# Reordered prologue: id broadcast through SBUF, row index and label mask on GpSimd, pair 1 peeled on ScalarE and VectorE

A Trainium2 kernel in raw Bass, reviewed for correctness before it was run.

## The reference

~~~python
import numpy as np
import jax
import jax.numpy as jnp
def _softmax(x, axis=-1):
    return jax.nn.softmax(x, axis=axis)
def _gelu(x):
    return jax.nn.gelu(x, approximate=True)
def _silu(x):
    return jax.nn.silu(x)
def _sigmoid(x):
    return jax.nn.sigmoid(x)
def _layernorm(x, axis=-1, eps=1e-05):
    m = jnp.mean(x, axis=axis, keepdims=True)
    v = jnp.var(x, axis=axis, keepdims=True)
    return (x - m) / jnp.sqrt(v + eps)
def _scatter_add(tgt, idx, src, axis=0):
    return tgt.at[idx].add(src)
def _segment_sum(src, seg, n):
    return jax.ops.segment_sum(src, seg, n)
kernel_name = 'mk_cond_resid_d2_seqx_r8_f5f0dd'
def setup_inputs(seed: int=0):
    np.random.seed(seed)
    _w = jnp.asarray
    def _rec_inputs():
        import jax
        import jax.numpy as jnp
        _rk = jax.random.key(seed)
        x = -7.109e-05 + 0.9999 * jax.random.normal(jax.random.fold_in(_rk, 1), (64, 32, 512), jnp.float32)
        _lenS = 32 - jax.random.randint(jax.random.fold_in(_rk, 7), (64,), 0, max(1, 32 // 4) + 1, jnp.int32)
        _lenS2 = 32 - jax.random.randint(jax.random.fold_in(_rk, 8), (64,), 0, max(1, 32 // 4) + 1, jnp.int32)
        itok_B_0_15 = jax.random.randint(jax.random.fold_in(_rk, 11), (64,), 0, 16, jnp.int32)
        itok_B_0_2 = jax.random.randint(jax.random.fold_in(_rk, 12), (64,), 0, 3, jnp.int32)
        return (x, itok_B_0_15, itok_B_0_2)
    x, itok_B_0_15, itok_B_0_2 = _rec_inputs()
    def _L0_cond_setup():
        import jax, jax.numpy as jnp
        import numpy as np
        NUM_CONDITIONS = 16
        IN_CH = 32
        OUT_CH = 32
        B = 64
        T = 512
        key = jax.random.key(seed)
        k_x, k_w, k_c = jax.random.split(key, 3)
        x = jax.random.normal(k_x, (B, IN_CH, T), dtype=jnp.float32)
        bound = float(np.sqrt(6.0 / IN_CH))
        weights = jax.random.uniform(k_w, (NUM_CONDITIONS, IN_CH, OUT_CH), dtype=jnp.float32, minval=-bound, maxval=bound)
        condition = jax.random.randint(k_c, (B,), 0, NUM_CONDITIONS, dtype=jnp.int64)
        return {'x': x, 'weights': weights, 'condition': condition}
    _L0_cond_all = _L0_cond_setup()
    _L0_cond_in = {k: v for k, v in _L0_cond_all.items() if k in ('weights',)}
    del _L0_cond_all
    def _L1_cond_setup():
        import jax, jax.numpy as jnp
        import numpy as np
        B, S, D_IN, D_OUT = (4, 256, 512, 512)
        R, NUM_LABELERS = (32, 5)
        LORA_SCALING = 16 / 32
        key = jax.random.key(seed)
        k1, k2, k3, k4, k5 = jax.random.split(key, 5)
        x = jax.random.normal(k1, (B, S, D_IN), dtype=jnp.float32)
        labeler_index = jax.random.randint(k2, (B,), 0, NUM_LABELERS, dtype=jnp.int64)
        W = jax.random.normal(k3, (D_OUT, D_IN), dtype=jnp.float32) * 0.02
        lora_A = jax.random.normal(k4, (NUM_LABELERS, D_IN, R), dtype=jnp.float32) * 0.02
        lora_B_w = jax.random.normal(k5, (D_OUT, R), dtype=jnp.float32) * 0.02
        return {'x': x, 'labeler_index': labeler_index, 'W': W, 'lora_A': lora_A, 'lora_B_w': lora_B_w}
    _L1_cond_all = _L1_cond_setup()
    _L1_cond_in = {k: v for k, v in _L1_cond_all.items() if k in ('W', 'lora_A', 'lora_B_w')}
    del _L1_cond_all
    return {'x': x, 'itok_B_0_15': itok_B_0_15, 'itok_B_0_2': itok_B_0_2, 'L0_cond_weights': _L0_cond_in['weights'], 'L1_cond_W': _L1_cond_in['W'], 'L1_cond_lora_A': _L1_cond_in['lora_A'], 'L1_cond_lora_B_w': _L1_cond_in['lora_B_w']}
def reference(x, itok_B_0_15, itok_B_0_2, L0_cond_weights, L1_cond_W, L1_cond_lora_A, L1_cond_lora_B_w):
    import jax
    import jax.numpy as jnp
    def _L0_cond_ref(x, weights, condition):
        import jax, jax.numpy as jnp
        import numpy as np
        NUM_CONDITIONS = 16
        IN_CH = 32
        OUT_CH = 32
        B = 64
        T = 512
        W = weights[condition]
        return jnp.einsum('bct,bcd->bdt', x, W)
    def _L1_cond_ref(x, labeler_index, W, lora_A, lora_B_w):
        import jax, jax.numpy as jnp
        import numpy as np
        B, S, D_IN, D_OUT = (4, 256, 512, 512)
        R, NUM_LABELERS = (32, 5)
        LORA_SCALING = 16 / 32
        base = jnp.einsum('bsi,oi->bso', x, W)
        labelers_A = lora_A[labeler_index]
        low = jnp.einsum('bsi,bir->bsr', x, labelers_A)
        delta = jnp.einsum('bsr,or->bso', low, lora_B_w) * LORA_SCALING
        return base + delta
    x = x + _L0_cond_ref(x, L0_cond_weights, itok_B_0_15)
    x = x + _L1_cond_ref(x, itok_B_0_2, L1_cond_W, L1_cond_lora_A, L1_cond_lora_B_w)
    return x
_drawn_inputs = setup_inputs
def setup_inputs(seed=0):
    import zlib
    import numpy as np
    out = dict(_drawn_inputs(seed))
    spreads = {}
    factors = {}
    for name, (base, spread) in spreads.items():
        noise = np.random.default_rng([zlib.crc32(name.encode()), seed]).standard_normal(out[name].shape)
        drawn = base * np.exp(spread * noise) if base else spread * noise
        out[name] = jnp.asarray(drawn.astype(out[name].dtype))
    for name, factor in factors.items():
        out[name] = (out[name] * factor).astype(out[name].dtype)
    return out
~~~

## The kernel before

This version passed the check below.

~~~python
from contextlib import ExitStack
import concourse.bass as bass
from concourse import mybir
F32 = mybir.dt.float32
F32R = mybir.dt.float32r
I32 = mybir.dt.int32
ALU = mybir.AluOpType
COPY = mybir.ActivationFunctionType.Copy
P = 128
def conditioned_lora_kernel(nc, x, cond, label, W0, W, A, Bw, out):
    B, S, T = x.shape
    NL, _, R = A.shape
    O = W.shape[0]
    BT = P // S
    TILES = B // BT
    PAIRS = TILES // 2
    C = T // P
    OC = O // P
    Q = P // R
    ROWS = 2 * P
    WARM = 5
    H = O // 2
    W_ORDER = (1, 0, 3, 2)
    LOOPS = PAIRS // 2 - 1
    assert S == R == 32 and NL == Q + 1 and T == O == 512
    J = T // Q
    assert J == P and C == J // R and C == Q
    x_pair = x.rearrange("(k b) s (q j) -> k q s b j", b=2 * BT, q=Q)
    x_tile = x.rearrange("(k b) s t -> k (b s) t", b=BT)
    A_cols = A.rearrange("l (p c) r -> p l (c r)", c=C)
    out_pair = out.rearrange("(k u b) s t -> k (b s) u t", u=2, b=BT)
    out_tile = out.rearrange("(k b) s t -> k (b s) t", b=BT)
    W0_rows = W0.rearrange("n c d -> (n c) d")
    with ExitStack() as ctx:
        def sb(name, shape, dt=F32):
            return ctx.enter_context(nc.sbuf_tensor(name, shape, dt))
        def ps(name, shape):
            return ctx.enter_context(nc.psum_tensor(name, shape, F32))
        def sem(name):
            return ctx.enter_context(nc.semaphore(name))
        warm = sb("warm", [P, P])
        ident = sb("ident", [P, P])
        fold_id = sb("fold_id", [P, R])
        fold_parts = sb("fold_parts", [P, 2, 2, 2, R])
        fold_to = sb("fold_to", [P, 2, 2, 2, R], F32R)
        block = sb("block", [P, BT])
        p_num = sb("p_num", [P, 1])
        group = sb("group", [P, 1])
        row_of = sb("row_of", [P, 1])
        ids_i = sb("ids_i", [1, 2, B], I32)
        ids_f = sb("ids_f", [1, 2, B])
        w0_row = sb("w0_row", [P, TILES], I32)
        keep = sb("keep", [P, B])
        w_sb = sb("w_sb", [P, OC, T])
        a_sb = sb("a_sb", [P, NL, C, R])
        bw_sb = sb("bw_sb", [P, OC, R])
        a_rep = sb("a_rep", [P, C, 2, 2, R], F32R)
        bw_rep = sb("bw_rep", [P, OC, 2, 2, R], F32R)
        a_stack = sb("a_stack", [P, T], F32R)
        b_stack = sb("b_stack", [P, O], F32R)
        a_diff = sb("a_diff", [P, C, Q, R])
        ad_hi = sb("ad_hi", [P, C, Q, R], F32R)
        ad_lo = sb("ad_lo", [P, C, Q, R], F32R)
        m_hi = sb("m_hi", [P, C, O], F32R)
        m_lo = sb("m_lo", [P, C, O], F32R)
        w0_sel = sb("w0_sel", [P, TILES, S])
        x_rows = sb("x_rows", [P, 2, T])
        x_sb = sb("x_sb", [P, 2, 2, BT, J])
        xt = sb("xt", [P, 2, C, P])
        xt_hi = sb("xt_hi", [P, 2, C, ROWS], F32R)
        xt_lo = sb("xt_lo", [P, 2, C, ROWS], F32R)
        mix = sb("mix", [P, 2, 2, S])
        diag = sb("diag", [P, 2, 2, BT, S])
        diag_hi = sb("diag_hi", [P, 2, 2, BT, S], F32R)
        diag_lo = sb("diag_lo", [P, 2, 2, BT, S], F32R)
        u_hi = sb("u_hi", [P, 2, O], F32R)
        u_lo = sb("u_lo", [P, 2, O], F32R)
        kept = sb("kept", [P, ROWS])
        kept_hi = sb("kept_hi", [P, ROWS], F32R)
        kept_lo = sb("kept_lo", [P, ROWS], F32R)
        low_stack = sb("low_stack", [P, ROWS], F32R)
        y_sb = sb("y_sb", [P, TILES, O])
        p_u = [ps(f"p_u{i}", [P, O]) for i in range(4)]
        p_y = [ps(f"p_y{i}", [P, O]) for i in range(2)]
        p_low = ps("p_low", [P, O])
        p_fold = ps("p_fold", [P, O])
        s_cond_in = sem("s_cond_in")
        s_label_in = sem("s_label_in")
        s_bw_in = sem("s_bw_in")
        s_a0_in = sem("s_a0_in")
        s_a_in = sem("s_a_in")
        s_w_in = [sem(f"s_w_in{i}") for i in range(OC)]
        s_rows_in = [sem(f"s_rows_in{i}") for i in range(2)]
        s_x_in = [sem(f"s_x_in{i}") for i in range(2)]
        s_w0_in = [sem(f"s_w0_in{i}") for i in range(2)]
        s_y_out = sem("s_y_out")
        s_warm = sem("s_warm")
        s_pool = sem("s_pool")
        s_dve = sem("s_dve")
        s_group = sem("s_group")
        s_ids = sem("s_ids")
        s_ids_all = sem("s_ids_all")
        s_w0_row = sem("s_w0_row")
        s_diag = sem("s_diag")
        s_diag_right = sem("s_diag_right")
        s_adiff = sem("s_adiff")
        s_adhi = sem("s_adhi")
        s_adlo = sem("s_adlo")
        s_rep = sem("s_rep")
        s_bT = sem("s_bT")
        s_aT = sem("s_aT")
        s_b_stack = sem("s_b_stack")
        s_a_stack = sem("s_a_stack")
        s_rows_t = sem("s_rows_t")
        s_m = sem("s_m")
        s_mhi = sem("s_mhi")
        s_mlo = sem("s_mlo")
        s_xt = sem("s_xt")
        s_xhi = sem("s_xhi")
        s_xlo = sem("s_xlo")
        s_diag32 = sem("s_diag32")
        s_diaghi = sem("s_diaghi")
        s_diaglo = sem("s_diaglo")
        s_low = sem("s_low")
        s_kept = sem("s_kept")
        s_kepthi = sem("s_kepthi")
        s_keptlo = sem("s_keptlo")
        s_fold = sem("s_fold")
        s_stack = sem("s_stack")
        s_u = sem("s_u")
        s_uhi = sem("s_uhi")
        s_ulo = sem("s_ulo")
        s_y = sem("s_y")
        s_y_copied = sem("s_y_copied")
        s_last = sem("s_last")
        left, right = slice(0, H), slice(H, O)
        halves = (left, right)
        blk = ctx.enter_context(nc.Block())
        @blk.sync
        def _(sp):
            def load(p, slot):
                for q in range(Q):
                    sp.dma_start(x_sb[R * q:R * (q + 1), slot].rearrange("s u b j -> s (u b) j"),
                                 x_pair[p, q]).then_inc(s_x_in[slot], 16)
            def store(p):
                sp.wait_ge(s_y_copied, 2 * p + 2)
                sp.dma_start(out_pair[p], y_sb[:, bass.ds(2 * p, 2)]).then_inc(s_y_out, 16)
            sp.dma_start(bw_sb[:], Bw.rearrange("(o p) r -> p o r", p=P)).then_inc(s_bw_in, 16)
            sp.dma_start(w_sb[:, 0], W[0:P, :]).then_inc(s_w_in[0], 16)
            sp.dma_start(x_rows[:, 0], x_tile[0]).then_inc(s_rows_in[0], 16)
            sp.dma_start(ids_i[:, 0], cond.unsqueeze(0)).then_inc(s_cond_in, 16)
            sp.dma_start(ids_i[:, 1], label.unsqueeze(0)).then_inc(s_label_in, 16)
            sp.dma_start(w_sb[:, 2], W[2 * P:3 * P, :]).then_inc(s_w_in[2], 16)
            sp.dma_start(x_rows[:, 1], x_tile[1]).then_inc(s_rows_in[1], 16)
            sp.dma_start(a_sb[:, 1:NL].rearrange("p l c r -> p l (c r)"), A_cols[:, 1:NL]).then_inc(s_a_in, 16)
            load(1, 1)
            load(2, 0)
            with sp.Fori(0, LOOPS - 1) as g:
                for slot in (1, 0):
                    sp.wait_ge(s_xt, 2 * (2 * g + 2 - slot))
                    load(2 * g + 4 - slot, slot)
                    store(2 * g + 1 - slot)
            sp.wait_ge(s_xt, 2 * (PAIRS - 3))
            load(PAIRS - 1, 1)
            store(PAIRS - 4)
            store(PAIRS - 3)
            store(PAIRS - 2)
            sp.wait_ge(s_y_copied, TILES - 1)
            sp.dma_start(out_tile[TILES - 2], y_sb[:, TILES - 2]).then_inc(s_y_out, 16)
            sp.wait_ge(s_last, 2)
            sp.dma_start(out_tile[TILES - 1], y_sb[:, TILES - 1]).then_inc(s_y_out, 16)
            sp.wait_ge(s_y_out, 16 * (PAIRS + 1))
        @blk.gpsimd
        def _(pool):
            nc.gpsimd.iota(p_num[:], pattern=[[0, 1]], base=0, channel_multiplier=1,
                           allow_small_or_imprecise_dtypes=True).then_inc(s_pool, 1)
            pool.wait_ge(s_pool, 1)
            nc.gpsimd.memset(ident[:], 0.0).then_inc(s_pool, 1)
            pool.wait_ge(s_pool, 2)
            nc.gpsimd.affine_select(out=ident[:], in_=ident[:], compare_op=ALU.not_equal, fill=1.0, base=0,
                                    pattern=[[-1, P]], channel_multiplier=1).then_inc(s_pool, 1)
            pool.wait_ge(s_pool, 3)
            nc.gpsimd.memset(fold_id[:], 0.0).then_inc(s_pool, 1)
            for j in range(Q):
                pool.wait_ge(s_pool, 4 + j)
                nc.gpsimd.affine_select(out=fold_id[:], in_=fold_id[:], compare_op=ALU.not_equal, fill=1.0,
                                        base=-R * j, pattern=[[-1, R]], channel_multiplier=1).then_inc(s_pool, 1)
            for o in W_ORDER[2:]:
                pool.wait_ge(s_w_in[o], 16)
                w_diag = w_sb[:, o, P * o:P * (o + 1)]
                nc.gpsimd.tensor_tensor(w_diag, w_diag, ident[:], ALU.add).then_inc(s_diag_right, 1)
            def gather(t):
                nc.gpsimd.indirect_dma_start(
                    out=w0_sel[:, t, :], out_offset=None, in_=W0_rows,
                    in_offset=bass.IndirectOffsetOnAxis(ap=w0_row[:, t:t + 1], axis=0),
                ).then_inc(s_w0_in[t // 2 % 2], 16)
            pool.wait_ge(s_a0_in, 16)
            pool.wait_ge(s_a_in, 16)
            nc.gpsimd.tensor_tensor(a_diff[:], a_sb[:, 1:NL].rearrange("p l c r -> p c l r"),
                                    a_sb[:, 0].unsqueeze(2).broadcast_to([P, C, Q, R]),
                                    ALU.subtract).then_inc(s_adiff, 1)
            pool.wait_ge(s_w0_row, BT)
            gather(0)
            gather(1)
            pool.wait_ge(s_adiff, 1)
            pool.wait_ge(s_adhi, 1)
            nc.gpsimd.tensor_tensor(ad_lo[:], a_diff[:], ad_hi[:].bitcast(F32), ALU.subtract).then_inc(s_adlo, 1)
            for p in range(1, PAIRS):
                if p >= 2:
                    pool.wait_ge(s_diag32, p - 1)
                gather(2 * p)
                gather(2 * p + 1)
        @blk.scalar
        def _(act):
            act.dma_start(a_sb[:, 0].rearrange("p c r -> p (c r)"), A_cols[:, 0]).then_inc(s_a0_in, 16)
            act.dma_start(w_sb[:, 1], W[P:2 * P, :]).then_inc(s_w_in[1], 16)
            act.dma_start(w_sb[:, 3], W[3 * P:4 * P, :]).then_inc(s_w_in[3], 16)
            def split_rows(u, bank):
                act.wait_ge(s_rows_t, u + 1)
                nc.scalar.activation(xt_hi[:, 0, :, P * u:P * (u + 1)],
                                     bank[:].rearrange("p (c r) -> p c r", c=C), COPY).then_inc(s_xhi, 1)
            def split_x(t, slot, u):
                act.wait_ge(s_xt, t - 1)
                nc.scalar.activation(xt_hi[:, slot, :, P * u:P * (u + 1)], xt[:, u], COPY).then_inc(s_xhi, 1)
            def split_u(n, u, bank, cols=slice(0, O)):
                act.wait_ge(s_u, n + 1)
                nc.scalar.activation(u_hi[:, u, cols], bank[:, cols], COPY).then_inc(s_uhi, 1)
            def copy_y(t, bank):
                act.wait_ge(s_y, t + 1)
                nc.scalar.activation(y_sb[:, bass.ds(t, 1)], bank[:].unsqueeze(1), COPY).then_inc(s_y_copied, 1)
            def split_m(half, b):
                act.wait_ge(s_m, 2 * half + b + 1)
                nc.scalar.activation(m_hi[:, 2 * b:2 * b + 2, halves[half]],
                                     p_u[2 * half + b][:].rearrange("p (c o) -> p c o", c=2), COPY).then_inc(s_mhi, 1)
            act.wait_ge(s_bT, 1)
            nc.scalar.activation(b_stack[:], p_y[0][:], COPY, scale=0.5).then_inc(s_b_stack, 1)
            act.wait_ge(s_aT, 1)
            nc.scalar.activation(a_stack[:], p_y[1][:], COPY).then_inc(s_a_stack, 1)
            split_m(0, 0)
            split_m(0, 1)
            split_rows(0, p_low)
            split_rows(1, p_fold)
            split_m(1, 0)
            split_m(1, 1)
            act.wait_ge(s_adiff, 1)
            nc.scalar.activation(ad_hi[:], a_diff[:], COPY).then_inc(s_adhi, 1)
            def hi_kept(p):
                act.wait_ge(s_kept, p + 1)
                nc.scalar.activation(kept_hi[:], kept[:], COPY).then_inc(s_kepthi, 1)
            def stack_low(p):
                act.wait_ge(s_fold, p + 1)
                nc.scalar.activation(low_stack[:], p_fold[:, 0:ROWS], COPY).then_inc(s_stack, 1)
            def hi_diag(p, slot):
                act.wait_ge(s_diag32, p + 1)
                nc.scalar.activation(diag_hi[:, slot], diag[:, slot], COPY).then_inc(s_diaghi, 1)
            split_x(2, 1, 0)
            split_x(3, 1, 1)
            hi_diag(0, 0)
            hi_kept(0)
            stack_low(0)
            split_u(0, 0, p_y[0])
            split_u(1, 1, p_y[1])
            def pair(p, slot, y_banks=p_y, last=False):
                hi_kept(p)
                copy_y(2 * p - 2, y_banks[0])
                if not last:
                    split_x(2 * p + 2, 1 - slot, 0)
                copy_y(2 * p - 1, y_banks[1])
                stack_low(p)
                if not last:
                    split_x(2 * p + 3, 1 - slot, 1)
                hi_diag(p, slot)
                if not last:
                    split_u(2 * p, 0, p_u[2 * slot])
                    split_u(2 * p + 1, 1, p_u[2 * slot + 1])
            pair(1, 1, y_banks=p_u[0:2])
            with act.Fori(0, LOOPS - 1) as g:
                for slot in (0, 1):
                    pair(2 * g + 2 + slot, slot)
            pair(PAIRS - 2, 0)
            pair(PAIRS - 1, 1, last=True)
            split_u(TILES - 2, 1, p_u[3], left)
            split_u(TILES - 1, 0, p_u[2])
            split_u(TILES, 1, p_u[0], right)
            copy_y(TILES - 2, p_y[0])
        @blk.vector
        def _(dve):
            chain = [0]
            def then_wait(ins):
                chain[0] += 1
                ins.then_inc(s_dve, 1)
                dve.wait_ge(s_dve, chain[0])
            def transpose_x(slot, u):
                nc.vector.transpose(xt[:, u].rearrange("p c (b s) -> p c b s", s=S),
                                    x_sb[:, slot, u].rearrange("p b (i c) -> p c b i", c=C)).then_inc(s_xt, 1)
            def split_rows(u, bank):
                dve.wait_ge(s_xhi, u + 1)
                cols = slice(P * u, P * (u + 1))
                nc.vector.tensor_tensor(xt_lo[:, 0, :, cols], bank[:].rearrange("p (c r) -> p c r", c=C),
                                        xt_hi[:, 0, :, cols].bitcast(F32), ALU.subtract).then_inc(s_xlo, 1)
            def split_x(t, slot, u):
                dve.wait_ge(s_xhi, t + 1)
                cols = slice(P * u, P * (u + 1))
                nc.vector.tensor_tensor(xt_lo[:, slot, :, cols], xt[:, u], xt_hi[:, slot, :, cols].bitcast(F32),
                                        ALU.subtract).then_inc(s_xlo, 1)
            def split_u(n, u, bank, cols=slice(0, O)):
                dve.wait_ge(s_uhi, n + 1)
                nc.vector.tensor_tensor(u_lo[:, u, cols], bank[:, cols], u_hi[:, u, cols].bitcast(F32),
                                        ALU.subtract).then_inc(s_ulo, 1)
            def keep_low(p):
                dve.wait_ge(s_low, p + 1)
                labels = keep[:, bass.ds(2 * BT * p, 2 * BT)].unsqueeze(2).broadcast_to([P, 2 * BT, S])
                nc.vector.tensor_tensor(kept[:].rearrange("p (b s) -> p b s", s=S),
                                        p_low[:, 0:ROWS].rearrange("p (b s) -> p b s", s=S),
                                        labels, ALU.mult).then_inc(s_kept, 1)
            def split_low(p):
                dve.wait_ge(s_kepthi, p + 1)
                nc.vector.tensor_tensor(kept_lo[:], kept[:], kept_hi[:].bitcast(F32),
                                        ALU.subtract).then_inc(s_keptlo, 1)
            nc.vector.memset(warm[:], 1.0).then_inc(s_warm, 1)
            for j in range(BT):
                nc.vector.memset(group[R * j:R * (j + 1)], float(j)).then_inc(s_group, 1)
            nc.vector.memset(block[:], 0.0).then_inc(s_group, 1)
            nc.vector.memset(fold_parts[:], 0.0).then_inc(s_group, 1)
            dve.wait_ge(s_group, BT + 2)
            for j in range(BT):
                nc.vector.memset(block[R * j:R * (j + 1), j:j + 1], 1.0).then_inc(s_group, 1)
            dve.wait_ge(s_pool, 1)
            then_wait(nc.vector.scalar_tensor_tensor(row_of[:], group[:], -float(R), p_num[:], ALU.mult, ALU.add))
            dve.wait_ge(s_bw_in, 16)
            bw_two = bw_sb[:].unsqueeze(2).broadcast_to([P, OC, 2, R])
            nc.vector.tensor_copy(bw_rep[:, :, 0], bw_two).then_inc(s_rep, 1)
            dve.wait_ge(s_rep, 1)
            nc.vector.tensor_tensor(bw_rep[:, :, 1], bw_two, bw_rep[:, :, 0].bitcast(F32),
                                    ALU.subtract).then_inc(s_rep, 1)
            dve.wait_ge(s_a0_in, 16)
            a_two = a_sb[:, 0].unsqueeze(2).broadcast_to([P, C, 2, R])
            nc.vector.tensor_copy(a_rep[:, :, :, 0], a_two).then_inc(s_rep, 1)
            dve.wait_ge(s_rep, 3)
            nc.vector.tensor_tensor(a_rep[:, :, :, 1], a_two, a_rep[:, :, :, 0].bitcast(F32),
                                    ALU.subtract).then_inc(s_rep, 1)
            dve.wait_ge(s_pool, 4 + Q)
            for part in range(2):
                nc.vector.tensor_copy(fold_parts[:, part, :, part],
                                      fold_id[:].unsqueeze(1).broadcast_to([P, 2, R])).then_inc(s_group, 1)
            dve.wait_ge(s_group, 2 * BT + 4)
            nc.vector.tensor_copy(fold_to[:], fold_parts[:]).then_inc(s_group, 1)
            for o in W_ORDER[:2]:
                dve.wait_ge(s_w_in[o], 16)
                w_diag = w_sb[:, o, P * o:P * (o + 1)]
                nc.vector.tensor_tensor(w_diag, w_diag, ident[:], ALU.add).then_inc(s_diag, 1)
            dve.wait_ge(s_cond_in, 16)
            dve.wait_ge(s_label_in, 16)
            nc.vector.tensor_copy(ids_f[:], ids_i[:]).then_inc(s_ids, 1)
            dve.wait_ge(s_ids_all, 1)
            cond_v = p_fold[:, 0:B].rearrange("p (k b) -> p b k", b=BT)
            for j in range(BT):
                quad = slice(R * j, R * (j + 1))
                nc.vector.tensor_scalar(w0_row[quad], cond_v[quad, j], float(S), row_of[quad, 0:1],
                                        ALU.mult, ALU.add).then_inc(s_w0_row, 1)
            nc.vector.tensor_scalar(keep[:], p_fold[:, B:2 * B], -1.0, group[:, 0:1], ALU.add,
                                    ALU.is_equal).then_inc(s_group, 1)
            def split_m(half, b):
                dve.wait_ge(s_mhi, 2 * half + b + 1)
                two, cols = slice(2 * b, 2 * b + 2), halves[half]
                nc.vector.tensor_tensor(m_lo[:, two, cols], p_u[2 * half + b][:].rearrange("p (c o) -> p c o", c=2),
                                        m_hi[:, two, cols].bitcast(F32), ALU.subtract).then_inc(s_mlo, 1)
            split_m(0, 0)
            split_m(0, 1)
            split_rows(0, p_low)
            split_rows(1, p_fold)
            split_m(1, 0)
            split_m(1, 1)
            def spread(p, slot, used):
                dve.wait_ge(s_w0_in[slot], 32 * used)
                nc.vector.tensor_tensor(mix[:, slot], w0_sel[:, bass.ds(2 * p, 2)],
                                        fold_id[:].unsqueeze(1).broadcast_to([P, 2, S]), ALU.add).then_inc(s_dve, 1)
                dve.wait_ge(s_dve, before_pairs + p + 1)
                nc.vector.tensor_tensor(diag[:, slot], mix[:, slot].unsqueeze(2).broadcast_to([P, 2, BT, S]),
                                        block[:].unsqueeze(1).unsqueeze(3).broadcast_to([P, 2, BT, S]),
                                        ALU.mult).then_inc(s_diag32, 1)
            def split_diag(p, slot):
                dve.wait_ge(s_diaghi, p + 1)
                nc.vector.tensor_tensor(diag_lo[:, slot], diag[:, slot], diag_hi[:, slot].bitcast(F32),
                                        ALU.subtract).then_inc(s_diaglo, 1)
            before_pairs = chain[0]
            dve.wait_ge(s_x_in[1], 16 * Q)
            transpose_x(1, 0)
            transpose_x(1, 1)
            split_x(2, 1, 0)
            split_x(3, 1, 1)
            spread(0, 0, used=1)
            dve.wait_ge(s_group, 2 * BT + 6)
            keep_low(0)
            split_low(0)
            split_diag(0, 0)
            split_u(0, 0, p_y[0])
            split_u(1, 1, p_y[1])
            def pair(p, slot, used, landed, last=False):
                keep_low(p)
                if not last:
                    dve.wait_ge(s_x_in[1 - slot], 16 * Q * landed)
                    transpose_x(1 - slot, 0)
                split_low(p)
                if not last:
                    transpose_x(1 - slot, 1)
                    split_x(2 * p + 2, 1 - slot, 0)
                spread(p, slot, used)
                if not last:
                    split_x(2 * p + 3, 1 - slot, 1)
                split_diag(p, slot)
                if not last:
                    split_u(2 * p, 0, p_u[2 * slot])
                    split_u(2 * p + 1, 1, p_u[2 * slot + 1])
            with dve.Fori(0, LOOPS) as g:
                for slot in (1, 0):
                    pair(2 * g + 2 - slot, slot, used=g + 2 - slot, landed=g + 2 - slot)
            pair(PAIRS - 1, 1, used=PAIRS // 2, landed=None, last=True)
            split_u(TILES - 2, 1, p_u[3], left)
            split_u(TILES - 1, 0, p_u[2])
            split_u(TILES, 1, p_u[0], right)
            for i, (bank, cols) in enumerate(((p_y[1], left), (p_u[1], right))):
                dve.wait_ge(s_y, TILES + i)
                nc.vector.tensor_copy(y_sb[:, TILES - 1, cols], bank[:, cols]).then_inc(s_last, 1)
        @blk.tensor
        def _(pe):
            mm = nc.tensor.matmul
            def low_pair(slot, waits=False):
                for c in range(C):
                    mm(p_low[:, 0:ROWS], ad_hi[:, c], xt_hi[:, slot, c], start=(c == 0), stop=False)
                    mm(p_low[:, 0:ROWS], ad_hi[:, c], xt_lo[:, slot, c], start=False, stop=False)
                if waits:
                    pe.wait_ge(s_adlo, 1)
                for c in range(C):
                    last = mm(p_low[:, 0:ROWS], ad_lo[:, c], xt_hi[:, slot, c], start=False, stop=(c == C - 1))
                last.then_inc(s_low, 1)
            def main_tile(bank, slot, u, cols=slice(0, O), half=None):
                to = bank[:, cols]
                rows = slice(P * u, P * (u + 1))
                for c in range(C):
                    if half is not None:
                        pe.wait_ge(s_mlo, 2 * half + c // 2 + 1)
                    mm(to, xt_hi[:, slot, c, rows], m_hi[:, c, cols], start=(c == 0 and half != 1), stop=False)
                    mm(to, xt_hi[:, slot, c, rows], m_lo[:, c, cols], start=False, stop=False)
                    mm(to, xt_lo[:, slot, c, rows], m_hi[:, c, cols], start=False, stop=False)
            def fold_pair():
                mm(p_fold[:, 0:ROWS], fold_to[:, 0], kept_hi[:], start=True, stop=False)
                mm(p_fold[:, 0:ROWS], fold_to[:, 1], kept_lo[:], start=False, stop=True).then_inc(s_fold, 1)
            def delta_tile(bank, u, cols=slice(0, O)):
                mm(bank[:, cols], low_stack[:, P * u:P * (u + 1)], b_stack[:, cols],
                   start=False, stop=True).then_inc(s_u, 1)
            def mix_tile(n, slot, u, to, cols=slice(0, O)):
                pe.wait_ge(s_uhi, n + 1)
                mm(to[:, cols], diag_hi[:, slot, u], u_hi[:, u, cols], start=True, stop=False)
                mm(to[:, cols], diag_lo[:, slot, u], u_hi[:, u, cols], start=False, stop=False)
                pe.wait_ge(s_ulo, n + 1)
                mm(to[:, cols], diag_hi[:, slot, u], u_lo[:, u, cols], start=False, stop=True).then_inc(s_y, 1)
            def transpose_w(k):
                half, o = k // 2, W_ORDER[k]
                rows_t = w_sb[:, o].rearrange("p (t c) -> p c t", c=C)
                for c in range(C):
                    at = H * (c % 2) + P * (o % 2)
                    mm(p_u[2 * half + c // 2][:, at:at + P], rows_t[:, c], ident[:],
                       start=(k % 2 == 0 and c % 2 == 0), stop=False, is_transpose=True)
            def lora_half(half):
                for c in range(C):
                    last = mm(p_u[2 * half + c // 2][:, H * (c % 2):H * (c % 2 + 1)], a_stack[:, P * c:P * (c + 1)],
                              b_stack[:, halves[half]], start=False, stop=(c % 2 == 1))
                    if c % 2 == 1:
                        last.then_inc(s_m, 1)
            def transpose_rows(u, bank):
                pe.wait_ge(s_rows_in[u], 16)
                rows_t = x_rows[:, u].rearrange("p (t c) -> p c t", c=C)
                for c in range(C):
                    last = mm(bank[:, P * c:P * (c + 1)], rows_t[:, c], ident[:], start=(c == 0), stop=(c == C - 1),
                              is_transpose=True)
                last.then_inc(s_rows_t, 1)
            pe.wait_ge(s_warm, 1)
            for i in range(WARM):
                mm(p_low[:, 0:P], warm[:], warm[:], start=True, stop=True)
            def transpose_groups(bank, source):
                for c in range(C):
                    last = mm(bank[:, P * c:P * (c + 1)], source[:, c].bitcast(F32), ident[:], start=(c == 0),
                              stop=(c == C - 1), is_transpose=True)
                return last
            def spread_ids():
                pe.wait_ge(s_ids, 1)
                mm(p_fold[:, 0:2 * B], warm[0:1, :], ids_f[:].rearrange("p u b -> p (u b)"), start=True,
                   stop=True).then_inc(s_ids_all, 1)
            pe.wait_ge(s_pool, 3)
            pe.wait_ge(s_rep, 2)
            transpose_groups(p_y[0], bw_rep).then_inc(s_bT, 1)
            pe.wait_ge(s_rep, 4)
            transpose_groups(p_y[1], a_rep).then_inc(s_aT, 1)
            pe.wait_ge(s_diag, 1)
            transpose_w(0)
            pe.wait_ge(s_diag, 2)
            transpose_w(1)
            spread_ids()
            pe.wait_ge(s_b_stack, 1)
            pe.wait_ge(s_a_stack, 1)
            lora_half(0)
            transpose_rows(0, p_low)
            pe.wait_ge(s_diag_right, 1)
            transpose_w(2)
            pe.wait_ge(s_diag_right, 2)
            transpose_w(3)
            lora_half(1)
            pe.wait_ge(s_w0_row, BT)
            pe.wait_ge(s_group, 2 * BT + 6)
            transpose_rows(1, p_fold)
            pe.wait_ge(s_xlo, 1)
            main_tile(p_y[0], 0, 0, left, half=0)
            pe.wait_ge(s_xlo, 2)
            main_tile(p_y[1], 0, 1, left, half=0)
            main_tile(p_y[0], 0, 0, right, half=1)
            pe.wait_ge(s_adhi, 1)
            low_pair(0, waits=True)
            main_tile(p_y[1], 0, 1, right, half=1)
            pe.wait_ge(s_keptlo, 1)
            fold_pair()
            pe.wait_ge(s_xlo, 4)
            low_pair(1)
            pe.wait_ge(s_stack, 1)
            delta_tile(p_y[0], 0)
            delta_tile(p_y[1], 1)
            main_tile(p_u[2], 1, 0)
            pe.wait_ge(s_diaglo, 1)
            mix_tile(0, 0, 0, p_u[0])
            mix_tile(1, 0, 1, p_u[1])
            pe.wait_ge(s_keptlo, 2)
            fold_pair()
            main_tile(p_u[3], 1, 1)
            pe.wait_ge(s_stack, 2)
            delta_tile(p_u[2], 0)
            delta_tile(p_u[3], 1)
            def pair(p, slot, last=False):
                pe.wait_ge(s_xlo, 2 * p + 2)
                low_pair(slot)
                pe.wait_ge(s_diaglo, p)
                pe.wait_ge(s_y_copied, 2 * p - 3)
                mix_tile(2 * p - 2, 1 - slot, 0, p_y[0])
                main_tile(p_u[2 * slot], slot, 0)
                pe.wait_ge(s_y_copied, 2 * p - 2)
                mix_tile(2 * p - 1, 1 - slot, 1, p_y[1])
                pe.wait_ge(s_keptlo, p + 1)
                fold_pair()
                if not last:
                    main_tile(p_u[2 * slot + 1], slot, 1)
                    pe.wait_ge(s_stack, p + 1)
                    delta_tile(p_u[2 * slot], 0)
                    delta_tile(p_u[2 * slot + 1], 1)
            with pe.Fori(0, LOOPS - 1) as g:
                for slot in (0, 1):
                    pair(2 * g + 2 + slot, slot)
            pair(PAIRS - 2, 0)
            pair(PAIRS - 1, 1, last=True)
            main_tile(p_u[3], 1, 1, left)
            pe.wait_ge(s_stack, PAIRS)
            delta_tile(p_u[3], 1, left)
            delta_tile(p_u[2], 0)
            main_tile(p_u[0], 1, 1, right)
            delta_tile(p_u[0], 1, right)
            pe.wait_ge(s_diaglo, PAIRS)
            pe.wait_ge(s_y_copied, TILES - 2)
            mix_tile(TILES - 1, 1, 0, p_y[0])
            mix_tile(TILES - 2, 1, 1, p_y[1], left)
            mix_tile(TILES, 1, 1, p_u[1], right)
_INS = ["x", "itok_B_0_15", "itok_B_0_2", "L0_cond_weights", "L1_cond_W", "L1_cond_lora_A", "L1_cond_lora_B_w"]
def kernel(**inputs):
    import numpy as np
    import concourse.bacc as bacc
    from concourse.bass_utils import run_bass_kernel_spmd
    nc = bacc.Bacc("TRN2", target_bir_lowering=False, num_devices=1)
    arrays, args = {}, []
    for name in _INS:
        a = np.ascontiguousarray(inputs[name])
        arrays[f"in_{name}"] = a
        args.append(nc.dram_tensor(f"in_{name}", a.shape, mybir.dt.from_np(a.dtype), kind="ExternalInput").ap())
    shape = inputs["x"].shape
    out = nc.dram_tensor("out_0", shape, F32, kind="ExternalOutput").ap()
    conditioned_lora_kernel(nc, *args, out)
    r = run_bass_kernel_spmd(nc, [arrays], core_ids=[0])
    return r.results[0]["out_0"]
~~~

## The change

The change shortens the start of the kernel. The id broadcast runs as a float32r matmul and is copied once to SBUF, so that GpSimd can build the gather indices and the label mask while VectorE goes on with the operand splits. VectorE adds the identity to the first two weight blocks earlier, so the weight transposes can begin sooner. Pair 1 leaves the generic `pair` body on ScalarE and VectorE, and the TensorE prologue is reordered around it, to overlap the second low-rank product, fold and x transposes with the tail of pair 0.

~~~diff
--- before.py
+++ after.py
@@ -17,9 +17,9 @@
     C = T // P
     OC = O // P
     Q = P // R
     ROWS = 2 * P
-    WARM = 5
+    WARM = 7
     H = O // 2
     W_ORDER = (1, 0, 3, 2)
     LOOPS = PAIRS // 2 - 1
     assert S == R == 32 and NL == Q + 1 and T == O == 512
@@ -47,9 +47,11 @@
         p_num = sb("p_num", [P, 1])
         group = sb("group", [P, 1])
         row_of = sb("row_of", [P, 1])
         ids_i = sb("ids_i", [1, 2, B], I32)
-        ids_f = sb("ids_f", [1, 2, B])
+        ids_r = sb("ids_r", [1, 2, B], F32R)
+        ones_r = sb("ones_r", [1, P], F32R)
+        ids_all = sb("ids_all", [P, 2, B])
         w0_row = sb("w0_row", [P, TILES], I32)
         keep = sb("keep", [P, B])
         w_sb = sb("w_sb", [P, OC, T])
         a_sb = sb("a_sb", [P, NL, C, R])
@@ -99,8 +101,11 @@
         s_dve = sem("s_dve")
         s_group = sem("s_group")
         s_ids = sem("s_ids")
         s_ids_all = sem("s_ids_all")
+        s_ids_sb = sem("s_ids_sb")
+        s_keep = sem("s_keep")
+        s_row_of = sem("s_row_of")
         s_w0_row = sem("s_w0_row")
         s_diag = sem("s_diag")
         s_diag_right = sem("s_diag_right")
         s_adiff = sem("s_adiff")
@@ -193,8 +198,18 @@
                 nc.gpsimd.indirect_dma_start(
                     out=w0_sel[:, t, :], out_offset=None, in_=W0_rows,
                     in_offset=bass.IndirectOffsetOnAxis(ap=w0_row[:, t:t + 1], axis=0),
                 ).then_inc(s_w0_in[t // 2 % 2], 16)
+            pool.wait_ge(s_group, BT)
+            pool.wait_ge(s_row_of, 1)
+            pool.wait_ge(s_ids_sb, 1)
+            cond_v = ids_all[:, 0].rearrange("p (k b) -> p b k", b=BT)
+            for j in range(BT):
+                quad = slice(R * j, R * (j + 1))
+                nc.gpsimd.tensor_scalar(w0_row[quad], cond_v[quad, j], float(S), row_of[quad, 0:1],
+                                        ALU.mult, ALU.add).then_inc(s_w0_row, 1)
+            nc.gpsimd.tensor_scalar(keep[:], ids_all[:, 1], -1.0, group[:, 0:1], ALU.add,
+                                    ALU.is_equal).then_inc(s_keep, 1)
             pool.wait_ge(s_a0_in, 16)
             pool.wait_ge(s_a_in, 16)
             nc.gpsimd.tensor_tensor(a_diff[:], a_sb[:, 1:NL].rearrange("p l c r -> p c l r"),
                                     a_sb[:, 0].unsqueeze(2).broadcast_to([P, C, Q, R]),
@@ -257,24 +272,32 @@
             split_x(3, 1, 1)
             hi_diag(0, 0)
             hi_kept(0)
             stack_low(0)
+            hi_kept(1)
+            split_x(4, 0, 0)
             split_u(0, 0, p_y[0])
             split_u(1, 1, p_y[1])
-            def pair(p, slot, y_banks=p_y, last=False):
+            stack_low(1)
+            hi_diag(1, 1)
+            split_x(5, 0, 1)
+            copy_y(0, p_u[0])
+            copy_y(1, p_u[1])
+            split_u(2, 0, p_u[2])
+            split_u(3, 1, p_u[3])
+            def pair(p, slot, last=False):
                 hi_kept(p)
-                copy_y(2 * p - 2, y_banks[0])
+                copy_y(2 * p - 2, p_y[0])
                 if not last:
                     split_x(2 * p + 2, 1 - slot, 0)
-                copy_y(2 * p - 1, y_banks[1])
+                copy_y(2 * p - 1, p_y[1])
                 stack_low(p)
                 if not last:
                     split_x(2 * p + 3, 1 - slot, 1)
                 hi_diag(p, slot)
                 if not last:
                     split_u(2 * p, 0, p_u[2 * slot])
                     split_u(2 * p + 1, 1, p_u[2 * slot + 1])
-            pair(1, 1, y_banks=p_u[0:2])
             with act.Fori(0, LOOPS - 1) as g:
                 for slot in (0, 1):
                     pair(2 * g + 2 + slot, slot)
             pair(PAIRS - 2, 0)
@@ -284,13 +307,8 @@
             split_u(TILES, 1, p_u[0], right)
             copy_y(TILES - 2, p_y[0])
         @blk.vector
         def _(dve):
-            chain = [0]
-            def then_wait(ins):
-                chain[0] += 1
-                ins.then_inc(s_dve, 1)
-                dve.wait_ge(s_dve, chain[0])
             def transpose_x(slot, u):
                 nc.vector.transpose(xt[:, u].rearrange("p c (b s) -> p c b s", s=S),
                                     x_sb[:, slot, u].rearrange("p b (i c) -> p c b i", c=C)).then_inc(s_xt, 1)
             def split_rows(u, bank):
@@ -325,9 +343,11 @@
             dve.wait_ge(s_group, BT + 2)
             for j in range(BT):
                 nc.vector.memset(block[R * j:R * (j + 1), j:j + 1], 1.0).then_inc(s_group, 1)
             dve.wait_ge(s_pool, 1)
-            then_wait(nc.vector.scalar_tensor_tensor(row_of[:], group[:], -float(R), p_num[:], ALU.mult, ALU.add))
+            nc.vector.scalar_tensor_tensor(row_of[:], group[:], -float(R), p_num[:], ALU.mult,
+                                           ALU.add).then_inc(s_row_of, 1)
+            nc.vector.tensor_copy(ones_r[:], warm[0:1, :]).then_inc(s_ids, 1)
             dve.wait_ge(s_bw_in, 16)
             bw_two = bw_sb[:].unsqueeze(2).broadcast_to([P, OC, 2, R])
             nc.vector.tensor_copy(bw_rep[:, :, 0], bw_two).then_inc(s_rep, 1)
             dve.wait_ge(s_rep, 1)
@@ -338,29 +358,23 @@
             nc.vector.tensor_copy(a_rep[:, :, :, 0], a_two).then_inc(s_rep, 1)
             dve.wait_ge(s_rep, 3)
             nc.vector.tensor_tensor(a_rep[:, :, :, 1], a_two, a_rep[:, :, :, 0].bitcast(F32),
                                     ALU.subtract).then_inc(s_rep, 1)
+            for o in W_ORDER[:2]:
+                dve.wait_ge(s_w_in[o], 16)
+                w_diag = w_sb[:, o, P * o:P * (o + 1)]
+                nc.vector.tensor_tensor(w_diag, w_diag, ident[:], ALU.add).then_inc(s_diag, 1)
             dve.wait_ge(s_pool, 4 + Q)
             for part in range(2):
                 nc.vector.tensor_copy(fold_parts[:, part, :, part],
                                       fold_id[:].unsqueeze(1).broadcast_to([P, 2, R])).then_inc(s_group, 1)
             dve.wait_ge(s_group, 2 * BT + 4)
             nc.vector.tensor_copy(fold_to[:], fold_parts[:]).then_inc(s_group, 1)
-            for o in W_ORDER[:2]:
-                dve.wait_ge(s_w_in[o], 16)
-                w_diag = w_sb[:, o, P * o:P * (o + 1)]
-                nc.vector.tensor_tensor(w_diag, w_diag, ident[:], ALU.add).then_inc(s_diag, 1)
             dve.wait_ge(s_cond_in, 16)
             dve.wait_ge(s_label_in, 16)
-            nc.vector.tensor_copy(ids_f[:], ids_i[:]).then_inc(s_ids, 1)
+            nc.vector.tensor_copy(ids_r[:], ids_i[:]).then_inc(s_ids, 1)
             dve.wait_ge(s_ids_all, 1)
-            cond_v = p_fold[:, 0:B].rearrange("p (k b) -> p b k", b=BT)
-            for j in range(BT):
-                quad = slice(R * j, R * (j + 1))
-                nc.vector.tensor_scalar(w0_row[quad], cond_v[quad, j], float(S), row_of[quad, 0:1],
-                                        ALU.mult, ALU.add).then_inc(s_w0_row, 1)
-            nc.vector.tensor_scalar(keep[:], p_fold[:, B:2 * B], -1.0, group[:, 0:1], ALU.add,
-                                    ALU.is_equal).then_inc(s_group, 1)
+            nc.vector.tensor_copy(ids_all[:].rearrange("p u b -> p (u b)"), p_fold[:, 0:2 * B]).then_inc(s_ids_sb, 1)
             def split_m(half, b):
                 dve.wait_ge(s_mhi, 2 * half + b + 1)
                 two, cols = slice(2 * b, 2 * b + 2), halves[half]
                 nc.vector.tensor_tensor(m_lo[:, two, cols], p_u[2 * half + b][:].rearrange("p (c o) -> p c o", c=2),
@@ -374,29 +388,39 @@
             def spread(p, slot, used):
                 dve.wait_ge(s_w0_in[slot], 32 * used)
                 nc.vector.tensor_tensor(mix[:, slot], w0_sel[:, bass.ds(2 * p, 2)],
                                         fold_id[:].unsqueeze(1).broadcast_to([P, 2, S]), ALU.add).then_inc(s_dve, 1)
-                dve.wait_ge(s_dve, before_pairs + p + 1)
+                dve.wait_ge(s_dve, p + 1)
                 nc.vector.tensor_tensor(diag[:, slot], mix[:, slot].unsqueeze(2).broadcast_to([P, 2, BT, S]),
                                         block[:].unsqueeze(1).unsqueeze(3).broadcast_to([P, 2, BT, S]),
                                         ALU.mult).then_inc(s_diag32, 1)
             def split_diag(p, slot):
                 dve.wait_ge(s_diaghi, p + 1)
                 nc.vector.tensor_tensor(diag_lo[:, slot], diag[:, slot], diag_hi[:, slot].bitcast(F32),
                                         ALU.subtract).then_inc(s_diaglo, 1)
-            before_pairs = chain[0]
             dve.wait_ge(s_x_in[1], 16 * Q)
             transpose_x(1, 0)
             transpose_x(1, 1)
             split_x(2, 1, 0)
             split_x(3, 1, 1)
             spread(0, 0, used=1)
-            dve.wait_ge(s_group, 2 * BT + 6)
+            dve.wait_ge(s_keep, 1)
             keep_low(0)
             split_low(0)
             split_diag(0, 0)
+            keep_low(1)
+            split_low(1)
+            dve.wait_ge(s_x_in[0], 16 * Q)
+            transpose_x(0, 0)
+            transpose_x(0, 1)
+            split_x(4, 0, 0)
             split_u(0, 0, p_y[0])
             split_u(1, 1, p_y[1])
+            spread(1, 1, used=1)
+            split_x(5, 0, 1)
+            split_diag(1, 1)
+            split_u(2, 0, p_u[2])
+            split_u(3, 1, p_u[3])
             def pair(p, slot, used, landed, last=False):
                 keep_low(p)
                 if not last:
                     dve.wait_ge(s_x_in[1 - slot], 16 * Q * landed)
@@ -411,11 +435,12 @@
                 split_diag(p, slot)
                 if not last:
                     split_u(2 * p, 0, p_u[2 * slot])
                     split_u(2 * p + 1, 1, p_u[2 * slot + 1])
-            with dve.Fori(0, LOOPS) as g:
-                for slot in (1, 0):
-                    pair(2 * g + 2 - slot, slot, used=g + 2 - slot, landed=g + 2 - slot)
+            with dve.Fori(0, LOOPS - 1) as g:
+                for slot in (0, 1):
+                    pair(2 * g + 2 + slot, slot, used=g + 2, landed=g + 2)
+            pair(PAIRS - 2, 0, used=PAIRS // 2, landed=PAIRS // 2)
             pair(PAIRS - 1, 1, used=PAIRS // 2, landed=None, last=True)
             split_u(TILES - 2, 1, p_u[3], left)
             split_u(TILES - 1, 0, p_u[2])
             split_u(TILES, 1, p_u[0], right)
@@ -483,10 +508,10 @@
                     last = mm(bank[:, P * c:P * (c + 1)], source[:, c].bitcast(F32), ident[:], start=(c == 0),
                               stop=(c == C - 1), is_transpose=True)
                 return last
             def spread_ids():
-                pe.wait_ge(s_ids, 1)
-                mm(p_fold[:, 0:2 * B], warm[0:1, :], ids_f[:].rearrange("p u b -> p (u b)"), start=True,
+                pe.wait_ge(s_ids, 2)
+                mm(p_fold[:, 0:2 * B], ones_r[:], ids_r[:].rearrange("p u b -> p (u b)"), start=True,
                    stop=True).then_inc(s_ids_all, 1)
             pe.wait_ge(s_pool, 3)
             pe.wait_ge(s_rep, 2)
             transpose_groups(p_y[0], bw_rep).then_inc(s_bT, 1)
@@ -495,20 +520,19 @@
             pe.wait_ge(s_diag, 1)
             transpose_w(0)
             pe.wait_ge(s_diag, 2)
             transpose_w(1)
+            transpose_rows(0, p_low)
             spread_ids()
             pe.wait_ge(s_b_stack, 1)
             pe.wait_ge(s_a_stack, 1)
             lora_half(0)
-            transpose_rows(0, p_low)
             pe.wait_ge(s_diag_right, 1)
             transpose_w(2)
             pe.wait_ge(s_diag_right, 2)
             transpose_w(3)
             lora_half(1)
-            pe.wait_ge(s_w0_row, BT)
-            pe.wait_ge(s_group, 2 * BT + 6)
+            pe.wait_ge(s_ids_sb, 1)
             transpose_rows(1, p_fold)
             pe.wait_ge(s_xlo, 1)
             main_tile(p_y[0], 0, 0, left, half=0)
             pe.wait_ge(s_xlo, 2)
@@ -516,22 +540,23 @@
             main_tile(p_y[0], 0, 0, right, half=1)
             pe.wait_ge(s_adhi, 1)
             low_pair(0, waits=True)
             main_tile(p_y[1], 0, 1, right, half=1)
+            pe.wait_ge(s_xlo, 4)
+            pe.wait_ge(s_kept, 1)
+            low_pair(1)
             pe.wait_ge(s_keptlo, 1)
             fold_pair()
-            pe.wait_ge(s_xlo, 4)
-            low_pair(1)
+            main_tile(p_u[2], 1, 0)
             pe.wait_ge(s_stack, 1)
             delta_tile(p_y[0], 0)
             delta_tile(p_y[1], 1)
-            main_tile(p_u[2], 1, 0)
+            pe.wait_ge(s_keptlo, 2)
+            fold_pair()
+            main_tile(p_u[3], 1, 1)
             pe.wait_ge(s_diaglo, 1)
             mix_tile(0, 0, 0, p_u[0])
             mix_tile(1, 0, 1, p_u[1])
-            pe.wait_ge(s_keptlo, 2)
-            fold_pair()
-            main_tile(p_u[3], 1, 1)
             pe.wait_ge(s_stack, 2)
             delta_tile(p_u[2], 0)
             delta_tile(p_u[3], 1)
             def pair(p, slot, last=False):
~~~

## The check

The check is the build for the chip, then a run in the instruction-level simulator with its race detector on. The run must end, and the outputs must be finite and agree with the reference within bounds. The ways it can end:

A. it passes
B. a data race: two accesses to the same memory (SBUF, PSUM or DRAM) that nothing orders, a PSUM bank conflict among them
C. a semaphore race: a wait that different increments can meet, or an increment or clear that is not ordered with a wait and can change what the wait sees
D. deadlock or hang: instructions wait on each other for ever, whether the build finds the cycle, the simulator stops, or the run times out
E. NaN or inf turns up in an output or on the way
F. wrong values: finite, but they differ from the reference by more than the check allows
G. a read of memory that was never written or still holds another tile's data, or an access out of bounds
H. the build refuses the kernel: no space, an operand or instruction that the hardware rules do not allow, or a check of the builder such as low-precision accumulation
I. the chip stops the program with an error

## The review, before the run

**Least trusted place: the moved identity add on VectorE.**

- The block `for o in W_ORDER[:2]: ... nc.vector.tensor_tensor(w_diag, w_diag, ident[:], ALU.add)` used to follow `dve.wait_ge(s_pool, 4 + Q)`. It now precedes that wait.
- GpSimd builds `ident` in two steps. The `memset` raises `s_pool` to 2 and the in-place `affine_select` raises it to 3, so a reader needs `s_pool >= 3`.
- VectorE's waits before the moved add are:
  - `s_group` BT+2, its own increments;
  - `dve.wait_ge(s_pool, 1)`, which covers only the iota of `p_num`;
  - `s_bw_in`, `s_a0_in` and `s_w_in[1]`/`s_w_in[0]`, loads that SP and ScalarE issue at the start without waiting on anything;
  - `s_rep` 1 and 3, its own increments.
- None of these carries GpSimd's second or third increment. GpSimd itself waits for `s_pool` 1 before it writes `ident`, so the one shared edge ends before both writes.
- TensorE's `pe.wait_ge(s_pool, 3)` orders TensorE's own reads only. GpSimd's adds for `W_ORDER[2:]` are safe behind its own waits.
- The weight load will probably land after `ident` is finished, so the numbers would come out right. That is timing, not order. The read on VectorE and the writes on GpSimd are unordered accesses to the same SBUF bytes.

**Id path**
- `s_ids` reaches 1 with `ones_r` and 2 with `ids_r`; `pe.wait_ge(s_ids, 2)` needs both.
- `ones_r` reads `warm` after the `s_group` wait, which later VectorE memsets raise, so the write is retired.
- Ids up to 15 are exact in float32r.
- `ids_all` is read after `s_ids_sb`, `row_of` after `s_row_of` and `group` after `s_group >= BT`; the first four increments are the group memsets, in order.
- The operands are now in SBUF, so GpSimd may read them. Gathers still wait for `s_w0_row` BT, and `keep_low(0)` waits for `s_keep`.
- `p_fold` is reused by `transpose_rows(1, p_fold)` only after `s_ids_sb`.

**Counters**
- No wait for `s_group` 2*BT+6 remains. `fold_to` is ordered before `fold_pair` through the later VectorE increment `s_keptlo`.
- `then_wait` is gone, so `s_dve` starts at zero and `p + 1` is correct.
- VectorE loop: p=2..5 with `used = landed = g+2`, giving 2,2,3,3. Pair 6 uses 4 and 4. `load(2, 0)` satisfies the new prologue wait on `s_x_in[0]`.

**Peeled pair 1**
- `low_pair(1)` overwrites `p_low` after `pe.wait_ge(s_kept, 1)`, so `keep_low(0)` has read it.
- `hi_kept(1)` follows `stack_low(0)`, which waited for `s_fold` 1. TensorE is done with `kept_hi`, and `kept_lo` is protected through `s_kepthi` 2.
- `split_x(4, 0, 0)` overwrites slot 0 of `xt_hi` after that same fold, which follows every slot 0 matmul in program order. `xt_lo` follows through `s_xhi` 5.
- The second fold waits for `s_stack` 1 in TensorE order, so `p_fold` has been evacuated. `low_stack` is rewritten after `s_u` 2.
- `u_hi` for tiles 2 and 3 is rewritten after `copy_y(0)` and `copy_y(1)` saw `s_y` 1 and 2.
- In pair 2, `s_y_copied` 1 and 2 protect `p_u[0]` and `p_u[1]`.

**Progress**
- `s_keptlo` 2 depends on `s_low` 2 and `s_fold` 1, both issued earlier by TensorE. `s_uhi` 1 depends on `s_xt` 3, which VectorE reaches before any wait on `s_uhi`. No cycle was found.
- `load(4, 0)` waits behind `store(0)`, needed only by VectorE's pair 3.

**Numerics and build**
- The arithmetic is unchanged and the new buffers are small. The GpSimd `tensor_scalar` with an int32 output and `is_equal` is the only new instruction form of note.

Chances: A 8%, B 84%, C 2%, D 1%, E 0.5%, F 1%, G 1%, H 2%, I 0.5%.

Forecast: B.

## The result

The version failed with a data race.

~~~text
RaceCondition: Single-core race (core 0)
READ(ident) without proper synchronization with prior op WRITE(ident) which is Pool instruction #8, but this READ is only synchronized with Pool instructions through #6.
Prior Instruction I-183 :  PL TensorScalarAffineSelect out=[dt.float32@ident_set:[[128, 128], [1, 128]]] in=[R[Pool_val_1065353216_184], dt.float32@ident_set:[[128, 128], [1, 128]]] base=0 pattern=[[-1, 128]] channel_multiplier=1 compare_op=AluOpType.not_equal fill_value=nan  update:S[s_pool]++1
Current Instruction I-489 : DVE TensorTensor wait:S[s_w_in1]>=16 out=[dt.float32@w_sb_set+640:[[2048, 128], [1, 128]]] in=[dt.float32@w_sb_set+640:[[2048, 128], [1, 128]], dt.float32@ident_set:[[128, 128], [1, 128]]] op=AluOpType.add  update:S[s_diag]++1
~~~

## The repair

A later version passed the same check. Against the failing version:

~~~diff
--- before.py
+++ after.py
@@ -203,12 +203,17 @@
             pool.wait_ge(s_row_of, 1)
             pool.wait_ge(s_ids_sb, 1)
             cond_v = ids_all[:, 0].rearrange("p (k b) -> p b k", b=BT)
+            pool.wait_ge(s_diag_right, 2)
             for j in range(BT):
                 quad = slice(R * j, R * (j + 1))
+                if j:
+                    pool.wait_ge(s_w0_row, j)
                 nc.gpsimd.tensor_scalar(w0_row[quad], cond_v[quad, j], float(S), row_of[quad, 0:1],
                                         ALU.mult, ALU.add).then_inc(s_w0_row, 1)
+            pool.wait_ge(s_w0_row, BT)
             nc.gpsimd.tensor_scalar(keep[:], ids_all[:, 1], -1.0, group[:, 0:1], ALU.add,
                                     ALU.is_equal).then_inc(s_keep, 1)
+            pool.wait_ge(s_keep, 1)
             pool.wait_ge(s_a0_in, 16)
             pool.wait_ge(s_a_in, 16)
             nc.gpsimd.tensor_tensor(a_diff[:], a_sb[:, 1:NL].rearrange("p l c r -> p c l r"),
@@ -359,6 +364,7 @@
             dve.wait_ge(s_rep, 3)
             nc.vector.tensor_tensor(a_rep[:, :, :, 1], a_two, a_rep[:, :, :, 0].bitcast(F32),
                                     ALU.subtract).then_inc(s_rep, 1)
+            dve.wait_ge(s_pool, 3)
             for o in W_ORDER[:2]:
                 dve.wait_ge(s_w_in[o], 16)
                 w_diag = w_sb[:, o, P * o:P * (o + 1)]
@@ -407,6 +413,7 @@
             keep_low(0)
             split_low(0)
             split_diag(0, 0)
+            dve.wait_ge(s_keptlo, 1)
             keep_low(1)
             split_low(1)
             dve.wait_ge(s_x_in[0], 16 * Q)
~~~

## Which parts matter

Each of these was run through the same check:

- only the part of the repair at lines 206 to 212 (from `for j in range(BT):`) of the failing version: failed with a data race, as before
- only the part of the repair at lines 362 to 362 (from `for o in W_ORDER[:2]:`) of the failing version: failed with a data race ("RaceCondition: Serialization hazard (Pool instruction with Q7 core 2 reading SBUF partitions 32-47 then Pool instruction with Q7 core 0 reading SBUF partitions 32-47): the earlier instruction is Pool instruction #15 and engine Pool is only synchronized with Pool instructions through #13 when the current instruction issues; two Q7 cores both reading, or both writing, the same 16 SBUF partitions at the same time can corrupt data and hang the Pool engine (seen on trn2 hardware). Make the Pool engine wait for the earlier instruction's completion before it is")
- only the part of the repair at lines 410 to 410 (from `keep_low(1)`) of the failing version: failed with a data race, as before
- the repair without its part at lines 206 to 212 (from `for j in range(BT):`) of the failing version: failed with a data race ("RaceCondition: Serialization hazard (Pool instruction with Q7 core 2 reading SBUF partitions 32-47 then Pool instruction with Q7 core 0 reading SBUF partitions 32-47): the earlier instruction is Pool instruction #15 and engine Pool is only synchronized with Pool instructions through #13 when the current instruction issues; two Q7 cores both reading, or both writing, the same 16 SBUF partitions at the same time can corrupt data and hang the Pool engine (seen on trn2 hardware). Make the Pool engine wait for the earlier instruction's completion before it is")
- the repair without its part at lines 362 to 362 (from `for o in W_ORDER[:2]:`) of the failing version: failed with a data race, as before
- the repair without its part at lines 410 to 410 (from `keep_low(1)`) of the failing version: failed with a data race ("RaceCondition: Single-core race (core 0) / WRITE(kept) without proper synchronization with prior op READ(kept) which is DVE instruction #38, but this WRITE is only synchronized with DVE instructions through #37. / Prior Instruction I-536 : DVE TensorTensor wait:S[s_kepthi]>=1 out=[dt.float32r@kept_lo_set:[[256, 128], [1, 256]]] in=[dt.float32@kept_set:[[256, 128], [1, 256]], dt.float32@kept_hi_set:[[256, 128], [1, 256]]] op=AluOpType.subtract  update:S[s_keptlo]++1")

## Why

**The reported fault.** The identity add on VectorE, `for o in W_ORDER[:2]:`, moved up past `dve.wait_ge(s_pool, 4 + Q)`. That wait had ordered it after GpSimd's construction of `ident`.

GpSimd raises `s_pool` to 1 with the iota of `p_num`, to 2 with the memset of `ident` and to 3 with the `affine_select` that writes the ones into `ident`. At its new place VectorE has passed only `dve.wait_ge(s_pool, 1)`. The waits in between are on VectorE's own increments or on loads, and none carries the later increments.

The message matches this count. The prior write is the `affine_select`, Pool instruction #8, so the memset is #7 and the iota #6. VectorE is "only synchronized with Pool instructions through #6". The reading instruction is the first add, the one that waits for `s_w_in1`.

**Its repair.** `dve.wait_ge(s_pool, 3)` before the loop cures it. GpSimd alone increments `s_pool`, and it waits between these steps, so 3 means that `ident` is complete. The repair without this line failed as before.

**Two more faults stand behind it.** With this line alone the check got further and stopped on a Pool hazard.

*Pool against Pool.* Counting on from #8, the memset of `fold_id` is #9, its four `affine_select` calls are #10 to #13, and the two `w_diag` adds are #14 and #15. The change put `w0_row` and `keep` on GpSimd right after those adds, with no wait for `s_diag_right` on GpSimd.

GpSimd reaches #13 only through VectorE, which waits for `s_pool` 4 + Q before it raises `s_ids_sb`. The add #15 spans all partitions, so core 2 reads 32–47. The message has core 0 reading the same partitions in the later instruction. That fits the `tensor_scalar` for j = 1, whose slice starts at partition 32, if the checker counts cores from the start partition.

`pool.wait_ge(s_diag_right, 2)` orders this pair. By the same rule `keep`, over all partitions, would meet the j = 1 slice, and `pool.wait_ge(s_w0_row, BT)` orders that.

*`kept` on VectorE.* `keep_low(1)` writes `kept`, which `split_low(0)` reads. Before the change, TensorE issued `low_pair(1)` after `pe.wait_ge(s_keptlo, 1)`. So `s_low` 2, on which `keep_low(1)` waits, also implied that `split_low(0)` was done.

Now `low_pair(1)` comes earlier, behind `pe.wait_ge(s_kept, 1)`. That proves only that `keep_low(0)` finished. The tool shows just that: the read is DVE #38, and the writer is synchronized through #37. `dve.wait_ge(s_keptlo, 1)` restores the order.

**What the runs decide.** All three parts are needed: leaving out any one fails. Only the `s_pool` wait answers the printed message; the other two parts do not touch `ident`.

**Not settled.** The waits inside the GpSimd part were not run one by one. The per-slice `pool.wait_ge(s_w0_row, j)` separates disjoint partition slices. `pool.wait_ge(s_keep, 1)` separates two instructions that both span all partitions. Whether the check needs either is not run. Nothing shows whether the failing version's output values would have been right.

## On a chip

The `ident` race could do harm on a chip: the Trainium skill, "Trainium Architecture — The Big Picture", says that engines run independently and that unsynchronised access to the same memory is a real hazard, and an early read would add an unfinished identity to the weights. Nothing shown says whether the weight load would in practice arrive late enough to hide it. For the Pool hazard behind it, the tool message itself reports corruption and hangs seen on trn2 hardware; for the rewrite of `kept`, a write after a read on one engine, nothing shown measures whether it does harm.

## The review in hindsight

The forecast and the cause were right. The deciding step was to list every wait that VectorE passes before the moved add and to find that `dve.wait_ge(s_pool, 1)` "covers only the iota of `p_num`".

Two real faults were passed over. In "`low_pair(1)` overwrites `p_low` after `pe.wait_ge(s_kept, 1)`, so `keep_low(0)` has read it", only the PSUM bank was checked. `kept`, which `keep_low(1)` rewrites, was never traced. The diff shows `low_pair(1)` moving above `pe.wait_ge(s_keptlo, 1)`, so `s_low` 2 stopped covering `split_low(0)`.

In "The operands are now in SBUF, so GpSimd may read them", legality was checked but not the order of the new Pool instructions against the two `w_diag` adds just before them. Neither add is waited for on GpSimd before the new slices, three of which start at partitions 32, 64 and 96. Repairing only the place that the review named would have failed the check again, as the run of that part shows.

## What to carry to other kernels

When an instruction moves above a wait, list every operand that the wait was protecting and find another wait, with its count, for each one. When the producer of a signal moves, here `low_pair(1)` and its `s_low`, recheck what the consumers of that signal had been getting through it, same-engine rewrites included. When work moves onto GpSimd, check it against the Pool instructions just before and after it: as the Pool hazard message here suggests, slices that start at other partitions can put two cores on the same 16 partitions. A race detector that stops at the first race hides the rest, so carry on with the review after the first find.
